# Causal multi-query attention, two layer norms and a top-2 expert layer

A Trainium2 kernel in raw Bass, and a series of changes to it. Each change is traced through the code, then its result is given.

The kernel runs B = 2 sequences, each in NG = 4 blocks of 512 tokens, with one hand-written program per engine and counted semaphores between them. PE projects queries, keys and values, scores 128 by 128 tiles for 16 heads into three PSUM slots and multiplies by the values; ACT exponentiates each tile into one of five `prob` buffers. Pool masks the diagonal tiles, and DVE and Pool add a query row's tiles by column ranges into `psum_k[q % 2]`, while `top[q % 2]` holds first the context and then the row sums. Before a block, `judge` compares squared norms with a threshold, and `guard` then either runs `row_maxima` on DVE or skips it. Setup staging views reuse the bytes of loop buffers, `ow_raw` those of `psum_k[0]`, so setup reads must come before the loop's first writes to those bytes.

## The inputs

The reference program's inputs, by name, type and shape:

~~~text
L0_attn_x: float32 [2, 2048, 512]
L0_attn_Wqkv_w: float32 [576, 512]
L0_attn_Wqkv_b: float32 [576]
L0_attn_out_w: float32 [512, 512]
L0_attn_out_b: float32 [512]
L0_ffn_router_w: float32 [8, 512]
L0_ffn_w1: float32 [8, 512, 128]
L0_ffn_w2: float32 [8, 128, 512]
L0_ffn_w3: float32 [8, 512, 128]
~~~

## The kernel

This version passes the check below. Parts that the changes do not touch are left out, as marked.

~~~python
from contextlib import ExitStack, nullcontext
import concourse.bass as bass
from concourse import mybir
F32, F32R, BF16, U32 = mybir.dt.float32, mybir.dt.float32r, mybir.dt.bfloat16, mybir.dt.uint32
ACT, ALU, AX = mybir.ActivationFunctionType, mybir.AluOpType, mybir.AxisListType.X
P = 128
B, S, D = 2, 2048, 512
H, HD = 16, 32
E, FF = 8, 128
EPS = 1e-5
SCALE = HD ** -0.5
BT = 512
NG = S // BT
DC = D // P
TB = BT // P
NQ = S // P
HC = P // HD
HJ = H // HC
W = H * P
HW = W // 2
PAIR = 2 * P
NP = 5
LAG = 2
CLAG = 2
DLAG = 4
DLAG0 = 3
BOUND = -1.0
BOUND_KV = 1e9
EARLY, LATE = range(5), range(5, E)
VCOLS = 1344
TILES = [(q, k) for q in range(NQ) for k in [q] + list(range(q))]
FIRST = [TILES.index((q, q)) for q in range(NQ)]
LAST = [FIRST[q] + q for q in range(NQ)]
NT = len(TILES)
ADDS = NT - NQ
PV_ORDER = [t for q in range(NQ) for t in
            ([FIRST[q] + 1, FIRST[q]] + list(range(FIRST[q] + 2, LAST[q] + 1)) if q % TB
             else range(FIRST[q], LAST[q] + 1))]
def denominators_at(t):
    return [q for q in range(NQ) if LAST[q] + (DLAG0 if q < TB else DLAG) == t]
def adds_until(t):
    return t - TILES[t][0] if t != FIRST[TILES[t][0]] else t - TILES[t][0] + 1
CHUNKS = [[(c, min(BT, (q + 1) * P - c)) for c in range(0, (q + 1) * P, BT)] for q in range(NQ)]
BLOCK_MAXIMA = [sum(H * len(CHUNKS[q]) for q in range(TB * g, TB * (g + 1))) for g in range(NG)]
def build(nc, xT, x, wqkvT, bq, bvk, owT, ob, rT, w1, w2, w3, out):
    ctx = ExitStack()
    with ctx:
        def sb(name, shape, dt=F32):
            return ctx.enter_context(nc.sbuf_tensor(name, shape, dt))
        def sem(name):
            return ctx.enter_context(nc.semaphore(name))
        wq_hi = sb("wq_hi", [P, DC, D + 2 * HD], F32R)
        wq_lo = sb("wq_lo", [P, DC, D + 2 * HD], F32R)
        ow_hi = sb("ow_hi", [P, DC, D], F32R)
        ow_lo = sb("ow_lo", [P, DC, D], F32R)
        rT_sb = sb("rT_sb", [P, DC, HD])
        fold_sel = sb("fold_sel", [P, E])
        w1_sb = sb("w1_sb", [P, E, DC, FF], BF16)
        w3_sb = sb("w3_sb", [P, E, DC, FF], BF16)
        w2_sb = sb("w2_sb", [P, E, D], BF16)
        bq_sb = sb("bq_sb", [P, DC])
        bvk_sb = sb("bvk_sb", [2 * HD, 1])
        ob_sb = sb("ob_sb", [P, D])
        ident = sb("ident", [P, P])
        ones = sb("ones", [P, HD])
        iota8 = sb("iota8", [P, E])
        mhalf = sb("mhalf", [P, TB])
        pick = sb("pick", [P, E], F32R)
        q_hi = sb("q_hi", [P, HJ, BT], F32R)
        q_lo = sb("q_lo", [P, HJ, BT], F32R)
        k_st = sb("k_st", [P, S], F32R)
        v_sb = sb("v_sb", [P, NQ, HD])
        q_st = [sb(f"q_st{i}", [P, H, PAIR], F32R) for i in range(2)]
        prob = [sb(f"prob{i}", [P, W]) for i in range(NP)]
        psum_k = [sb(f"psum_k{i}", [P, W]) for i in range(2)]
        rden = sb("rden", [P, BT])
        ctxn = sb("ctxn", [P, HJ, BT])
        head_pick = sb("head_pick", [P, HC], BF16)
        ones_b = sb("ones_b", [HD, 1], BF16)
        norms = sb("norms", [P, 2])
        top_norms = sb("top_norms", [P, 2])
        kv_top = sb("kv_top", [P, 1])
        verdict = sb("verdict", [P, 3])
        no_shift = sb("no_shift", [P, 1], mybir.dt.int32)
        causal_min = sb("causal_min", [P, P])
        chunk_max = sb("chunk_max", [P, NG])
        row_max = sb("row_max", [P, TB, H])
        minus_max = sb("minus_max", [P, TB, H])
        res = [sb(f"res{i}", [P, TB, D]) for i in range(2)]
        stats = sb("stats", [P, TB, 6])
        mv = sb("mv", [P, TB, 2])
        rstd = sb("rstd", [P, TB])
        rsc = sb("rsc", [P, TB, E])
        top8 = sb("top8", [P, TB, E])
        tidx = sb("tidx", [P, TB, E], U32)
        tix = sb("tix", [P, TB, 2])
        dtop = sb("dtop", [P, TB])
        etop = sb("etop", [P, TB])
        den2 = sb("den2", [P, TB])
        wtop = sb("wtop", [P, TB, 2])
        g01 = sb("g01", [P, TB, 2, E])
        gate = sb("gate", [P, TB, E])
# ... lines 103 to 120 left out
        sc = ctx.enter_context(nc.psum_tensor("sc", [P, 3, 2, 512], F32))
        LOW = [sc[:, i // 2, i % 2, :] for i in range(6)]
        top = [ctx.enter_context(nc.psum_tensor(f"bank{i}", [P, 512], F32)) for i in (6, 7)]
# ... lines 124 to 127 left out
        ow_high = sem("ow_high")
        ow_low = sem("ow_low")
        weights_in = sem("weights_in")
        experts_in = sem("experts_in")
        const_step = sem("const_step")
        consts_ready = sem("consts_ready")
        pick_ready = sem("pick_ready")
        rT_cleared = sem("rT_cleared")
        xT_in = sem("xT_in")
# ... lines 137 to 196 left out
        GAIN = {
# ... lines 198 to 214 left out
        def count(b, s, n):
            assert n > 0, (s, n)
            return b * GAIN[s] + n
        def if_more(eng, b, g):
            return eng.If(b < B - 1) if g + 1 == NG else nullcontext()
        def gate_bank(e):
            return top[(e + 1) % 2]
        def q_bank(g, j):
            return LOW[j - 2] if g == 0 and j >= 2 else top[j % 2][:, :]
        def free_slot(g):
            return (2 * FIRST[TB * (g + 1) % NQ] + 2) % 3
        def early_down(g):
            return free_slot(g) == 5 % 3
        def down_bank(g, t):
            return LOW[2 * free_slot(g) + t] if t < 2 else top[t - 2][:, :]
# ... lines 230 to 234 left out
            def load_x(seq, g):
                sp.dma_start(res[g % 2][:, :, :], x[seq, (g % NG) * BT:(g % NG + 1) * BT, :]
                             .rearrange("(t p) d -> p t d", p=P)).then_inc(res_in[g % 2], 16)
            def stack_queries(b, g):
                sp.wait_ge(low_out, count(b, low_out, 5 * (g + 1)))
                for half in range(2):
                    for c in range(HC):
                        for part in range(4):
                            src = (q_hi, q_hi, q_lo, q_lo)[part]
                            sp.dma_start(
                                q_st[half][part * HD:(part + 1) * HD, c * HJ:(c + 1) * HJ, :].bitcast(F32),
                                src[c * HD:(c + 1) * HD, :, half * PAIR:(half + 1) * PAIR].bitcast(F32),
                            ).then_inc(stack_in[half][c], 16)
# ... lines 248 to 251 left out
                def sequence_of(g):
                    return b if g < NG else nc.s_assert_within(
                        b + 1, 1, B - 1, skip_runtime_bounds_check_because="if_more is around it")
                def load_xT(g):
                    sp.dma_start(xT_raw[g % 2], xT[sequence_of(g), :, (g % NG) * BT:(g % NG + 1) * BT]
                                 .rearrange("(c p) t -> p c t", p=P)).then_inc(xT_in, 16)
                def store(g):
                    for t in range(TB):
                        sp.wait_ge(out_ready, count(b, out_ready, TB * g + t + 1))
                        sp.sem_inc(waited_apart, 1)
                        row = g * BT + t * P
                        sp.dma_start(out[b, row:row + P, :], res[g % 2][:, t, :]).then_inc(stored[g % 2], 16)
                for g in range(NG):
                    if g:
                        store(g - 1)
                    with if_more(sp, b, g):
                        if g:
                            sp.wait_ge(stored[(g + 1) % 2], count(b, stored[(g + 1) % 2], 16 * TB * ((g + 1) // 2)))
                            sp.sem_inc(waited_apart, 1)
                        load_xT(g + 1)
                        sp.wait_ge(xT_low, count(b, xT_low, g + 1))
                        sp.sem_inc(waited_apart, 1)
                        load_x(sequence_of(g + 1), g + 1)
                        stack_queries(b, g + 1)
                store(NG - 1)
                sp.wait_ge(stored[(NG - 1) % 2], count(b, stored[(NG - 1) % 2], GAIN[stored[(NG - 1) % 2]]))
                sp.sem_inc(waited_apart, 1)
            sp.wait_ge(stored[0], B * GAIN[stored[0]])
            sp.wait_ge(stored[1], B * GAIN[stored[1]])
        @block.gpsimd
        def _(pool):
            steps = [0]
            def step(ins):
                steps[0] += 1
                ins.then_inc(const_step, 1)
                pool.wait_ge(const_step, steps[0])
            nc.gpsimd.memset(rT_sb[:, :, :], 0.0).then_inc(rT_cleared, 1)
            step(nc.gpsimd.memset(ident[:, :], 0.0))
            step(nc.gpsimd.affine_select(out=ident[:, :], in_=ident[:, :], compare_op=ALU.not_equal, fill=1.0,
                                         base=0, pattern=[[-1, P]], channel_multiplier=1))
            step(nc.gpsimd.memset(pick_f, 0.0))
            for off in (0, E):
                step(nc.gpsimd.affine_select(out=pick_f, in_=pick_f, compare_op=ALU.not_equal,
                                             fill=1.0, base=-off, pattern=[[-1, E]],
                                             channel_multiplier=1))
            for e in range(E):
                step(nc.gpsimd.memset(iota8[:, e:e + 1], float(e)))
            step(nc.gpsimd.memset(ones[:, :], 1.0))
            step(nc.gpsimd.memset(ones_b[:, :], 1.0))
            step(nc.gpsimd.memset(kv_top[:, :], 0.0))
            step(nc.gpsimd.memset(head_pick[:, :], 1.0))
            step(nc.gpsimd.affine_select(out=head_pick[:, :], in_=head_pick[:, :], compare_op=ALU.is_ge, fill=0.0,
                                         base=0, pattern=[[-HD, HC]], channel_multiplier=1))
            step(nc.gpsimd.affine_select(out=head_pick[:, :], in_=head_pick[:, :], compare_op=ALU.is_ge, fill=0.0,
                                         base=HD - 1, pattern=[[HD, HC]], channel_multiplier=-1))
            step(nc.gpsimd.memset(causal_min[:, :], 3e38))
            step(nc.gpsimd.affine_select(out=causal_min[:, :], in_=causal_min[:, :], compare_op=ALU.is_ge,
                                         fill=-3e38, base=0, pattern=[[-1, P]], channel_multiplier=1))
            step(nc.gpsimd.memset(mhalf[:, :], -0.5))
            step(nc.gpsimd.memset(ghl[:, :, :], 0.0))
            step(nc.gpsimd.memset(fold_sel[:, :], 0.0))
            for c in range(HC):
                step(nc.gpsimd.affine_select(out=fold_sel[:, :], in_=fold_sel[:, :], compare_op=ALU.not_equal,
                                             fill=1.0, base=-c * HD, pattern=[[-1, E]], channel_multiplier=1))
            nc.gpsimd.memset(rden[:, :], 0.0).then_inc(consts_ready, 1)
            pool.wait_ge(first_in[DC - 1], 2 * 16)
            for dst, src in ((w1_sb, w1), (w3_sb, w3)):
                for c in range(DC):
                    pool.dma_start(dst[:, :, c, :], src[:, c * P:(c + 1) * P, :].rearrange("e p f -> p e f")).then_inc(experts_in, 16)
            pool.dma_start(w2_sb[:, :, :], w2.rearrange("e f d -> f e d")).then_inc(experts_in, 16)
            def top_of_norms(b, g):
                pool.wait_ge(norms_ready, count(b, norms_ready, g + 1))
                pool.sem_inc(waited_apart, 1)
                nc.gpsimd.partition_all_reduce(top_norms[:, :], norms[:, :], P,
                                               bass.bass_isa.ReduceOp.max).then_inc(top_ready, 1)
            top_of_norms(0, 0)
            pool.wait_ge(weights_in, 3 * 16)
            pool.wait_ge(ow_low, 1)
            with pool.Fori(0, B) as b:
                def mask(q):
                    t = FIRST[q]
                    for half in range(2):
                        pool.wait_ge(exped, count(b, exped, 2 * t + half + 1))
                        pool.sem_inc(waited_apart, 1)
                        tile = prob[t % NP][:, half * HW:(half + 1) * HW].rearrange("p (h q) -> p h q", h=H // 2)
                        nc.gpsimd.affine_select(out=tile, in_=tile, compare_op=ALU.is_ge, fill=0.0, base=0,
                                                pattern=[[0, H // 2], [1, P]], channel_multiplier=-1).then_inc(masked, 1)
                def add(t):
                    q, _ = TILES[t]
                    acc, cols = psum_k[q % 2], slice(VCOLS, W)
                    pool.wait_ge(exped, count(b, exped, 2 * (t + 1)))
                    first = prob[(t - 1) % NP] if t - 1 == FIRST[q] else acc
                    if t - 1 == FIRST[q]:
                        pool.wait_ge(masked, count(b, masked, 2 * (q + 1)))
                        if q >= 3:
                            pool.wait_ge(summed, count(b, summed, q - 1))
                    else:
                        pool.wait_ge(add_g, count(b, add_g, adds_until(t) - 1))
                    nc.gpsimd.tensor_tensor(out=acc[:, cols], in0=first[:, cols],
                                            in1=prob[t % NP][:, cols], op=ALU.add).then_inc(add_g, 1)
                def add_bias(g, t):
                    pool.wait_ge(res_in[g % 2], count(b, res_in[g % 2], 16 * (g // 2 + 1)))
                    nc.gpsimd.tensor_tensor(out=res[g % 2][:, t, :], in0=res[g % 2][:, t, :],
                                            in1=ob_sb[:, :], op=ALU.add).then_inc(biased, 1)
                def make_rstd(n):
                    pool.wait_ge(mv_ready, count(b, mv_ready, n))
                    pool.sem_inc(waited_apart, 1)
                    nc.gpsimd.tensor_scalar(rstd[:, :], mv[:, :, 1], EPS, None, ALU.add).then_inc(eps_in, 1)
                    pool.wait_ge(eps_in, count(b, eps_in, n))
                    nc.gpsimd.tensor_tensor(out=rstd[:, :], in0=rstd[:, :], in1=mhalf[:, :],
                                            op=ALU.pow).then_inc(rstd_ready, 1)
                for g in range(NG):
                    for q in range(TB * g, TB * (g + 1)):
                        mask(q)
                        if q == TB * g and g:
                            make_rstd(2 * g)
                        if q % TB and q > 1:
                            add(LAST[q - 1])
                        for t in range(FIRST[q] + 1, LAST[q] + (q % TB == TB - 1)):
                            add(t)
                        for t in ([0], [1], [2, 3], [])[q % TB]:
                            add_bias(g, t)
                    with if_more(pool, b, g):
                        pool.wait_ge(xT_high, count(b, xT_high, g + 1))
                        nc.gpsimd.tensor_tensor(out=xT_lo, in0=xT_raw[(g + 1) % 2],
                                                in1=xT_hi.bitcast(F32), op=ALU.subtract).then_inc(xT_low, 1)
                    make_rstd(2 * g + 1)
                    with if_more(pool, b, g):
                        top_of_norms(b, g + 1)
                make_rstd(2 * NG)
        @block.scalar
        def _(act):
            for c in range(DC):
                act.dma_start(wq_raw[c], wqkvT[c * P:(c + 1) * P, :]).then_inc(first_in[c], 16)
            act.dma_start(bq_sb[:, :], bq).then_inc(biases_in, 16)
            act.dma_start(bvk_sb[:, :], bvk).then_inc(biases_in, 16)
            act.wait_ge(rT_cleared, 1)
            nc.scalar.activation(etop[:, :], rT_sb[:, 0, E:E + TB], ACT.Copy)
            for c in range(DC):
                act.wait_ge(first_in[c], 2 * 16)
                nc.scalar.activation(wq_hi[:, c, :], wq_raw[c], ACT.Copy).then_inc(first_high, 1)
                nc.scalar.activation(xT_hi[:, c, :], xT_raw[0][:, c, :], ACT.Copy).then_inc(first_high, 1)
            act.dma_start(rT_sb[:, :, 0:E], rT.rearrange("(c p) e -> p c e", p=P)).then_inc(weights_in, 16)
            act.dma_start(ob_sb[:, :], ob.rearrange("(a n) -> a n", a=1).broadcast_to([P, D])).then_inc(weights_in, 16)
            act.dma_start(ow_raw, owT.rearrange("(c p) e -> p c e", p=P)).then_inc(weights_in, 16)
            act.wait_ge(biases_in, 2 * 16)
            def split_high_k(b, g):
                act.wait_ge(projected, count(b, projected, 5 * g + 1))
                cols = slice((g % NG) * BT, (g % NG + 1) * BT)
                nc.scalar.activation(vT_sb[:, :], LOW[4][0:HD, :], ACT.Identity, bias=bvk_sb[0:HD, :])
                for part in (0, 2):
                    last = nc.scalar.activation(k_st[part * HD:(part + 1) * HD, cols], LOW[4][HD:2 * HD, :],
                                                ACT.Identity, bias=bvk_sb[HD:2 * HD, :])
                last.then_inc(high_out, 1)
            def square_kv(b, g):
                cols = slice((g % NG) * BT, (g % NG + 1) * BT)
                if g:
                    act.wait_ge(normed, count(b, normed, g))
                act.wait_ge(high_out, count(b, high_out, 5 * g + 1))
                nc.scalar.activation(squares_kv[:, 0, :], vT_sb[:, :], ACT.Square)
                nc.scalar.activation(squares_kv[:, 1, :], k_st[0:HD, cols].bitcast(F32), ACT.Square)
            def split_high_q(b, g, j):
                act.wait_ge(projected, count(b, projected, 5 * g + 2 + j))
                nc.scalar.activation(q_hi[:, j, :], q_bank(g, j), ACT.Identity,
                                     bias=bq_sb[:, j:j + 1]).then_inc(high_out, 1)
            def square_q(b, g, j):
                act.wait_ge(high_out, count(b, high_out, 5 * g + 2 + j))
                ins = nc.scalar.activation(squares[:, j, :], q_hi[:, j, :].bitcast(F32), ACT.Square)
                if j == HJ - 1:
                    ins.then_inc(squared, 1)
# ... lines 422 to 430 left out
            act.wait_ge(const_step, 6)
            nc.scalar.activation(pick[:, :], pick_f, ACT.Copy).then_inc(pick_ready, 1)
            nc.scalar.activation(gT[:, :], rden[:, :], ACT.Copy).then_inc(pick_ready, 1)
            act.wait_ge(pick_ready, 2)
            with act.Fori(0, B) as b:
                def exp_tile(t):
# ... lines 437 to 447 left out
                    for half in range(2):
                        act.wait_ge(scored, count(b, scored, 2 * t + half + 1))
                        nc.scalar.activation(prob[t % NP][:, half * HW:(half + 1) * HW],
                                             sc[:, (2 * t + half) % 3, :, :].rearrange("p m n -> p (m n)"), ACT.Exp,
                                             scale=SCALE).then_inc(exped, 1)
                def split_high_context(g, t):
                    if t % 2 == 0:
                        for c in range(HC):
                            arrived = stack_in[t // 2][c]
                            act.wait_ge(arrived, count(b, arrived, 64 * (g + 1)))
                    act.wait_ge(ctx_out, count(b, ctx_out, TB * g + t + 1))
                    toks = slice(t * P, (t + 1) * P)
                    nc.scalar.activation(ctx_hi[:, :, toks], ctxn[:, :, toks], ACT.Copy).then_inc(ctx_high, 1)
                def split_high_x(g):
                    act.wait_ge(xT_in, count(b, xT_in, 16 * g))
                    nc.scalar.activation(xT_hi, xT_raw[g % 2], ACT.Copy).then_inc(xT_high, 1)
                def keep_x1Tb(g):
                    for t in range(TB):
                        act.wait_ge(x1T_ready, count(b, x1T_ready, TB * g + t + 1))
                        nc.scalar.activation(x1Tb[:, :, t * P:(t + 1) * P], x1T[:, :, t * P:(t + 1) * P],
                                             ACT.Copy).then_inc(x1Tb_ready, 1)
# ... lines 469 to 476 left out
                        if e == 2:
                            act.wait_ge(gates_turned, count(b, gates_turned, g + 1))
                            nc.scalar.activation(gT[0:2 * E, :], top[0][0:2 * E, :], ACT.Copy).then_inc(gT_ready, 1)
                for g in range(NG):
                    t1 = LAST[TB * g + TB - 1]
                    for t in range(FIRST[TB * g], t1 + 1):
                        exp_tile(t)
                        if t == t1 - 1:
                            split_high_context(g, 0)
                    split_high_context(g, 1)
                    with if_more(act, b, g):
                        split_high_x(g + 1)
                    split_high_context(g, 2)
                    split_high_context(g, TB - 1)
                    with if_more(act, b, g):
                        split_high_k(b, g + 1)
                        square_kv(b, g + 1)
                        for j in range(3):
                            split_high_q(b, g + 1, j)
                            square_q(b, g + 1, j)
                    keep_x1Tb(g)
                    with if_more(act, b, g):
                        split_high_q(b, g + 1, 3)
                        square_q(b, g + 1, 3)
                    finish(g)
        @block.vector
        def _(dve):
            for c in range(DC):
                dve.wait_ge(first_high, 2 * c + 1)
                nc.vector.tensor_tensor(wq_lo[:, c, :], wq_raw[c], wq_hi[:, c, :].bitcast(F32),
                                        ALU.subtract).then_inc(first_low, 1)
                dve.wait_ge(first_high, 2 * c + 2)
                nc.vector.tensor_tensor(xT_lo[:, c, :], xT_raw[0][:, c, :], xT_hi[:, c, :].bitcast(F32),
                                        ALU.subtract).then_inc(first_low, 1)
            dve.wait_ge(consts_ready, 1)
            dve.wait_ge(biases_in, 2 * 16)
            def split_low_k(b, g):
                cols = slice((g % NG) * BT, (g % NG + 1) * BT)
                dve.wait_ge(high_out, count(b, high_out, 5 * g + 1))
                for part in (1, 3):
                    last = nc.vector.scalar_tensor_tensor(
                        out=k_st[part * HD:(part + 1) * HD, cols], in0=LOW[4][HD:2 * HD, :],
                        scalar=bvk_sb[HD:2 * HD, :], in1=k_st[0:HD, cols].bitcast(F32),
                        op0=ALU.add, op1=ALU.subtract)
                last.then_inc(low_out, 1)
            def split_low_q(b, g, j):
                dve.wait_ge(high_out, count(b, high_out, 5 * g + 2 + j))
                nc.vector.scalar_tensor_tensor(
                    out=q_lo[:, j, :], in0=q_bank(g, j), scalar=bq_sb[:, j:j + 1],
                    in1=q_hi[:, j, :].bitcast(F32), op0=ALU.add, op1=ALU.subtract).then_inc(low_out, 1)
            def keep_v(b, g):
                dve.wait_ge(vT_turned, count(b, vT_turned, g + 1))
                nc.vector.tensor_copy(v_sb[:, TB * (g % NG):TB * (g % NG + 1), :],
                                      LOW[5][:, 0:TB * HD].rearrange("p (t d) -> p t d", t=TB)).then_inc(v_ready, 1)
            def fold_norms(b, g):
                dve.wait_ge(normed, count(b, normed, g + 1))
                if g:
                    dve.wait_ge(top_ready, count(b, top_ready, g))
                    dve.sem_inc(waited_apart, 1)
                src = LOW[5]
                nc.vector.reduce_max(norms[:, 0:1], src[:, 0:TB * H], AX)
                nc.vector.reduce_max(norms[:, 1:2], src[:, TB * H:TB * (H + 1)], AX).then_inc(norms_ready, 1)
            def judge(b, g):
                done = [4 * g]
                def guard_link(ins):
                    done[0] += 1
                    ins.then_inc(guard_step, 1)
                    dve.wait_ge(guard_step, count(b, guard_step, done[0]))
                    dve.sem_inc(waited_apart, 1)
                dve.wait_ge(top_ready, count(b, top_ready, g + 1))
                if g % NG:
                    guard_link(nc.vector.tensor_tensor(kv_top[:, :], kv_top[:, :], top_norms[:, 1:2], ALU.max))
                else:
                    guard_link(nc.vector.tensor_copy(kv_top[:, :], top_norms[:, 1:2]))
                guard_link(nc.vector.tensor_tensor(verdict[:, 0:1], kv_top[:, :], top_norms[:, 0:1], ALU.mult))
                guard_link(nc.vector.tensor_scalar(verdict[:, 1:2], verdict[:, 0:1], -1.0, None, ALU.is_le))
                guard_link(nc.vector.tensor_scalar(verdict[:, 2:3], kv_top[:, :], BOUND_KV ** 2, None, ALU.is_le))
                nc.vector.tensor_tensor(no_shift[:, :], verdict[:, 1:2], verdict[:, 2:3],
                                        ALU.mult).then_inc(verdict_ready, 1)
            split_low_k(0, 0)
            keep_v(0, 0)
            for j in range(HJ):
                split_low_q(0, 0, j)
            fold_norms(0, 0)
            judge(0, 0)
            dve.wait_ge(ow_high, 1)
            nc.vector.tensor_tensor(ow_lo[:, :, :], ow_raw, ow_hi[:, :, :].bitcast(F32),
                                    ALU.subtract).then_inc(ow_low, 1)
            dve.wait_ge(pick_ready, 2)
            with dve.Fori(0, B) as b:
                steps = [0]
                def step(ins):
                    steps[0] += 1
                    ins.then_inc(v_step, 1)
                    dve.wait_ge(v_step, count(b, v_step, steps[0]))
                    dve.sem_inc(waited_apart, 1)
                def add(t):
                    q, _ = TILES[t]
                    acc = psum_k[q % 2]
                    dve.wait_ge(exped, count(b, exped, 2 * (t + 1)))
                    first = prob[(t - 1) % NP] if t - 1 == FIRST[q] else acc
                    if t - 1 == FIRST[q]:
                        dve.wait_ge(masked, count(b, masked, 2 * (q + 1)))
                        if q >= 3:
                            dve.wait_ge(summed, count(b, summed, q - 1))
                    else:
                        dve.wait_ge(add_v, count(b, add_v, adds_until(t) - 1))
                    nc.vector.tensor_tensor(acc[:, 0:VCOLS], first[:, 0:VCOLS], prob[t % NP][:, 0:VCOLS],
                                            ALU.add).then_inc(add_v, 1)
                def row_maxima(g):
                    n, done = sum(BLOCK_MAXIMA[:g]), [sum(map(max_steps, range(g)))]
                    def max_link(ins):
                        done[0] += 1
                        ins.then_inc(max_step, 1)
                        dve.wait_ge(max_step, count(b, max_step, done[0]))
                        dve.sem_inc(waited_apart, 1)
                    for q in range(TB * g, TB * (g + 1)):
                        for h in range(H):
                            for i, (start, width) in enumerate(CHUNKS[q]):
                                n += 1
                                dve.wait_ge(max_scored, count(b, max_scored, n))
                                src = LOW[(n - 1) % 4]
                                if i == len(CHUNKS[q]) - 1:
                                    if width > P:
                                        nc.vector.tensor_copy(rden[:, 0:width - P], src[:, 0:width - P])
                                    max_link(nc.vector.tensor_tensor(rden[:, width - P:width], src[:, width - P:width],
                                                                     causal_min[:, :], ALU.min))
                                    src = rden
                                ins = nc.vector.reduce_max(chunk_max[:, i:i + 1], src[:, 0:width], AX)
                                ins.then_inc(max_read, 1)
                                dve.wait_ge(max_read, count(b, max_read, n))
                                dve.sem_inc(waited_apart, 1)
                            max_link(nc.vector.reduce_max(row_max[:, q % TB, h:h + 1],
                                                          chunk_max[:, 0:len(CHUNKS[q])], AX))
                    nc.vector.tensor_scalar(minus_max[:, :, :], row_max[:, :, :], -1.0, None,
                                            ALU.mult).then_inc(max_ready, 1)
                    assert done[0] == sum(map(max_steps, range(g + 1)))
                def guard(g):
                    dve.wait_ge(verdict_ready, count(b, verdict_ready, g + 1))
                    dve.sem_inc(waited_apart, 1)
                    with dve.If(dve.value_load(no_shift[0:1, 0:1]) == 1):
                        dve.sem_inc(max_read, BLOCK_MAXIMA[g])
                        dve.sem_inc(max_step, max_steps(g))
                        dve.sem_inc(max_ready, 1)
                    with dve.Else():
                        row_maxima(g)
                def copy_context(q):
                    dve.wait_ge(pv_done, count(b, pv_done, LAST[q] + 1))
                    at = (q % TB) * P
                    nc.vector.tensor_copy(ctxn[:, :, at:at + P],
                                          top[q % 2][:, :].rearrange("p (j q) -> p j q", j=HJ)).then_inc(ctx_copied, 1)
                def normalise_context(q):
                    if q:
                        dve.wait_ge(ctx_out, count(b, ctx_out, q))
                    dve.wait_ge(summed, count(b, summed, q + 1))
                    nc.vector.reciprocal(rden[:, :], top[q % 2][:, :]).then_inc(rden_ready, 1)
                    dve.wait_ge(rden_ready, count(b, rden_ready, q + 1))
                    at = (q % TB) * P
                    nc.vector.tensor_tensor(ctxn[:, :, at:at + P], ctxn[:, :, at:at + P],
                                            rden[:, :].rearrange("p (j q) -> p j q", j=HJ),
                                            ALU.mult).then_inc(ctx_out, 1)
                def split_low_context(g, t):
                    dve.wait_ge(ctx_high, count(b, ctx_high, TB * g + t + 1))
                    toks = slice(t * P, (t + 1) * P)
                    nc.vector.tensor_tensor(ctx_lo[:, :, toks], ctxn[:, :, toks],
                                            ctx_hi[:, :, toks].bitcast(F32), ALU.subtract).then_inc(ctx_low, 1)
                def residual(g, t, src, done):
                    r = res[g % 2][:, t, :]
                    ins = nc.vector.tensor_tensor(r, src, r, ALU.add)
                    ins.then_inc(done, 1)
                    dve.wait_ge(done, count(b, done, TB * g + t + 1))
                    step(nc.vector.bn_stats(stats[:, t, :], r))
                    return nc.vector.bn_aggr(mv[:, t, :], stats[:, t, :])
                def normalise(g, n, done):
                    dve.wait_ge(rstd_ready, count(b, rstd_ready, n))
                    for t in range(TB):
                        r = res[g % 2][:, t, :]
                        nc.vector.tensor_scalar(r, r, mv[:, t, 0:1], rstd[:, t:t + 1],
                                                ALU.subtract, ALU.mult).then_inc(done, 1)
# ... lines 656 to 678 left out
                def route(g):
# ... lines 680 to 693 left out
                    dve.wait_ge(etop_ready, count(b, etop_ready, g + 1))
                    step(nc.vector.tensor_scalar(den2[:, :], etop[:, :], 1.0, None, ALU.add))
                    step(nc.vector.reciprocal(wtop[:, :, 0], den2[:, :]))
                    step(nc.vector.tensor_tensor(wtop[:, :, 1], etop[:, :], wtop[:, :, 0], ALU.mult))
# ... lines 698 to 708 left out
                def times_linear(g, e):
                    dve.wait_ge(silu_done, count(b, silu_done, E * g + e + 1))
                    nc.vector.tensor_tensor(prod[e % 4], LOW[2 * (e % 3) + 1], silu[e % 4], ALU.mult).then_inc(prod_done, 1)
# ... lines 712 to 723 left out
                def finish_experts(g):
                    for t in range(TB):
                        dve.wait_ge(down_done, count(b, down_done, TB * g + t + 1))
                        last = residual(g, t, down_bank(g, t), resid2)
                    last.then_inc(mv_ready, 1)
                    normalise(g, 2 * g + 2, out_ready)
                for g in range(NG):
# ... lines 731 to 734 left out
                    for t in range(t0, t1 + 1):
                        if t > t1 - 2:
                            split_low_context(g, t - t1 + 1)
                        if t != FIRST[TILES[t][0]]:
                            add(t)
                        if t - CLAG >= t0 and t - CLAG in LAST:
                            copy_context(LAST.index(t - CLAG))
                        for q in denominators_at(t):
                            if q >= TB * g:
# ... lines 744 to 754 left out
        def _(pe):
            def product(dst, stationary, moving, c, cols):
                for n, (i, j) in enumerate(((0, 0), (1, 0), (0, 1))):
                    last = nc.tensor.matmul(dst, stationary[i][:, c, cols], moving[j][:, c, :],
                                            start=(c == 0 and n == 0), stop=(c == DC - 1 and n == 2))
                return last
            def project_kv(b, g):
                pe.wait_ge(xT_low, count(b, xT_low, g))
                for c in range(DC):
                    last = product(LOW[4][0:2 * HD, :], (wq_hi, wq_lo), (xT_hi, xT_lo), c, slice(D, D + 2 * HD))
                last.then_inc(projected, 1)
            def project_q(b, g, j):
                if j >= 2:
                    pe.wait_ge(low_out, count(b, low_out, 5 * g + j))
                else:
                    pe.wait_ge(rden_ready, count(b, rden_ready, TB * g - 1 + j))
                for c in range(DC):
                    last = product(q_bank(g, j), (wq_hi, wq_lo), (xT_hi, xT_lo), c, slice(j * P, (j + 1) * P))
                last.then_inc(projected, 1)
            def turn_v(b, g):
                pe.wait_ge(high_out, count(b, high_out, 5 * g + 1))
                pe.sem_inc(waited_apart, 1)
                for t in range(TB):
                    last = nc.tensor.transpose(LOW[5][:, t * HD:(t + 1) * HD],
                                               vT_sb[:, t * P:(t + 1) * P], ident[0:HD, 0:HD])
                last.then_inc(vT_turned, 1)
# ... lines 781 to 804 left out
            with pe.Fori(0, B) as b:
# ... lines 806 to 884 left out
                def attend_tiles(g, shift):
                    t0, t1 = FIRST[TB * g], LAST[TB * g + TB - 1]
                    for t in range(t0, t1 + 1):
                        scores(t, g, shift)
                        if t == t0 and g:
                            finish_experts(g - 1)
                        if t - LAG >= t0:
                            times_values(PV_ORDER[t - LAG])
                        for q in denominators_at(t):
                            if q >= TB * g:
                                denominators(q)
                    for t in range(t1 - LAG + 1, t1 + 1):
                        times_values(PV_ORDER[t])
                def project_out(g, t):
                    pe.wait_ge(ctx_low, count(b, ctx_low, TB * g + t + 1))
                    for c in range(DC):
                        last = product(LOW[t], (ctx_hi, ctx_lo), (ow_hi, ow_lo), c, slice(t * P, (t + 1) * P))
                    last.then_inc(outproj, 1)
                def turn_x1(g):
                    for t in range(TB):
                        pe.wait_ge(x1_ready, count(b, x1_ready, TB * g + t + 1))
                        for c in range(DC):
                            last = nc.tensor.transpose(LOW[t][:, c * P:(c + 1) * P],
                                                       res[g % 2][:, t, c * P:(c + 1) * P], ident[:, :])
                        last.then_inc(x1_turned, 1)
                def finish_attention(g):
                    if g == 0:
                        pe.wait_ge(ow_low, 1)
                    project_out(g, 0)
                    project_out(g, 1)
# ... lines 915 to 927 left out
                def route(g):
# ... lines 929 to 932 left out
                    if g == 0:
                        pe.wait_ge(weights_in, 3 * 16)
                        pe.wait_ge(experts_in, (2 * DC + 1) * 16)
                        pe.wait_ge(pick_ready, 2)
                    for c in range(DC):
                        last = nc.tensor.matmul(top[0][c * HD:(c + 1) * HD, :], rT_sb[:, c, :], x1T[:, c, :],
# ... lines 939 to 950 left out
                def up(g, e):
                    if e >= 3:
                        pe.wait_ge(prod_done, count(b, prod_done, E * g + e - 2))
                    for n, w in enumerate((w1_sb, w3_sb)):
                        for c in range(DC):
                            last = nc.tensor.matmul(LOW[2 * (e % 3) + n], w[:, e, c, :], x1Tb[:, c, :],
                                                    start=(c == 0), stop=(c == DC - 1))
                    last.then_inc(up_done, 1)
                def gate_rows(g, e):
                    if e >= 2:
                        pe.wait_ge(h_done, count(b, h_done, E * g + e - 1))
                    nc.tensor.matmul(gate_bank(e)[:, :], pick[:, e:e + 1].broadcast_to([P, P]), gT[:, :], start=True, stop=True).then_inc(gate_done, 1)
                def down(g, t, experts):
                    for e in experts:
                        if t == 0:
                            pe.wait_ge(h_done, count(b, h_done, E * g + e + 1))
                        last = nc.tensor.matmul(down_bank(g, t), hT[:, e, t * P:(t + 1) * P], w2_sb[:, e, :],
                                                start=(e == 0), stop=(e == E - 1))
                    if experts[-1] == E - 1:
                        last.then_inc(down_done, 1)
# ... lines 971 to 996 left out
                def finish_experts(g):
                    for t in range(TB):
                        down(g, t, LATE if t < 2 and early_down(g) else range(E))
# ... lines 1000 to 1005 left out
V_STEPS = NG * (2 * TB + 11)
def max_steps(g):
    return 2 * H * TB
def kernel(L0_attn_x, L0_attn_Wqkv_w, L0_attn_Wqkv_b, L0_attn_out_w, L0_attn_out_b,
# ... lines 1010 to 1030 left out
    args = {n: nc.dram_tensor(f"in_{n}", a.shape, mybir.dt.from_np(a.dtype), kind="ExternalInput").ap()
            for n, a in arrays.items()}
    out = nc.dram_tensor("out_x", (B, S, D), F32, kind="ExternalOutput").ap()
# ... lines 1034 to 1037 left out
~~~

## The check

Each version is built for the chip and then run in the instruction-level simulator with its race detector on. The run must end, and the outputs must be finite and agree with the reference within bounds. A version can fail by a data race (a PSUM bank conflict among them), a semaphore race, a deadlock, NaN or inf, wrong values, a read of memory that it has not written, or a refusal by the build. The simulator fills memory that was never written with NaN and refuses most reads of bytes that still belong to an earlier tile.

## Change 1, to the kernel above

~~~diff
--- before.py
+++ after.py
@@ -326,7 +326,6 @@
                                                bass.bass_isa.ReduceOp.max).then_inc(top_ready, 1)
             top_of_norms(0, 0)
             pool.wait_ge(weights_in, 3 * 16)
-            pool.wait_ge(ow_low, 1)
             with pool.Fori(0, B) as b:
                 def mask(q):
                     t = FIRST[q]
~~~

The change removes Pool's wait on `ow_low` that stood just before its batch loop. Two things are to be checked: whether every Pool write in the loop to bytes that `ow_raw` may share comes after DVE's subtraction into `ow_lo` has read them, and whether the waits Pool keeps, such as `exped` and `masked`, carry that order by themselves.

`judge` tests the norm product with `ALU.is_le` against -1.0. A product of squared norms is not negative, so `no_shift` is 0 and `guard` always runs `row_maxima`. DVE, a strict FIFO, issues it after the subtraction into `ow_lo`. Block 0 takes 64 maxima from `LOW[(n - 1) % 4]`; these four banks are two of the three `sc` slots that score tiles overwrite. The block ends by writing `minus_max` with `max_ready`. `ACT.Exp` carries only `scale=SCALE` and no bias, so the shift enters through PE's `scores`, which therefore follow `row_maxima` and with it the read of `ow_raw`.

Pool's first loop instruction is `mask(0)`, held until `exped` is 1. That increment needs `scored` 1, hence `scores(0)`. Every later Pool write stands behind this wait: `add(2)` needs `exped` 6, and `add(4)`, the first into `psum_k[0]`, needs `exped` 10 and `masked` 6. DVE's own `add(4)` follows its `max_step` waits. The chain subtraction, maxima, scores, exponentials, Pool is complete without `ow_low`.

Verdict: it passes the check.

Result: the version passed the check.

## Change 2, on top of change 1

This one passes the check and is taken as given; a later change starts from it.

~~~diff
--- before.py
+++ after.py
@@ -24,7 +24,7 @@
 CLAG = 2
 DLAG = 4
 DLAG0 = 3
-BOUND = -1.0
+BOUND = 60.0
 BOUND_KV = 1e9
 EARLY, LATE = range(5), range(5, E)
 VCOLS = 1344
@@ -548,7 +548,7 @@
                 else:
                     guard_link(nc.vector.tensor_copy(kv_top[:, :], top_norms[:, 1:2]))
                 guard_link(nc.vector.tensor_tensor(verdict[:, 0:1], kv_top[:, :], top_norms[:, 0:1], ALU.mult))
-                guard_link(nc.vector.tensor_scalar(verdict[:, 1:2], verdict[:, 0:1], -1.0, None, ALU.is_le))
+                guard_link(nc.vector.tensor_scalar(verdict[:, 1:2], verdict[:, 0:1], (BOUND / SCALE) ** 2, None, ALU.is_le))
                 guard_link(nc.vector.tensor_scalar(verdict[:, 2:3], kv_top[:, :], BOUND_KV ** 2, None, ALU.is_le))
                 nc.vector.tensor_tensor(no_shift[:, :], verdict[:, 1:2], verdict[:, 2:3],
                                         ALU.mult).then_inc(verdict_ready, 1)
@@ -561,7 +561,6 @@
             dve.wait_ge(ow_high, 1)
             nc.vector.tensor_tensor(ow_lo[:, :, :], ow_raw, ow_hi[:, :, :].bitcast(F32),
                                     ALU.subtract).then_inc(ow_low, 1)
-            dve.wait_ge(pick_ready, 2)
             with dve.Fori(0, B) as b:
                 steps = [0]
                 def step(ins):
~~~

## Change 3, to the kernel above

~~~diff
--- before.py
+++ after.py
@@ -24,7 +24,7 @@
 CLAG = 2
 DLAG = 4
 DLAG0 = 3
-BOUND = -1.0
+BOUND = 45.0
 BOUND_KV = 1e9
 EARLY, LATE = range(5), range(5, E)
 VCOLS = 1344
@@ -549,7 +549,7 @@
                 else:
                     guard_link(nc.vector.tensor_copy(kv_top[:, :], top_norms[:, 1:2]))
                 guard_link(nc.vector.tensor_tensor(verdict[:, 0:1], kv_top[:, :], top_norms[:, 0:1], ALU.mult))
-                guard_link(nc.vector.tensor_scalar(verdict[:, 1:2], verdict[:, 0:1], -1.0, None, ALU.is_le))
+                guard_link(nc.vector.tensor_scalar(verdict[:, 1:2], verdict[:, 0:1], (BOUND / SCALE) ** 2, None, ALU.is_le))
                 guard_link(nc.vector.tensor_scalar(verdict[:, 2:3], kv_top[:, :], BOUND_KV ** 2, None, ALU.is_le))
                 nc.vector.tensor_tensor(no_shift[:, :], verdict[:, 1:2], verdict[:, 2:3],
                                         ALU.mult).then_inc(verdict_ready, 1)
~~~

The change sets `BOUND` to 45 and makes `judge` compare the norm product with `(BOUND / SCALE) ** 2` instead of -1.0. Two things are to be checked: whether the skip branch of `guard` leaves `max_read`, `max_step` and `max_ready` at the counts later waits expect, and whether unshifted exponentials in `prob` and their sums stay finite and accurate.

The skip branch adds `BLOCK_MAXIMA[g]` to `max_read`, `max_steps(g)` to `max_step` and 1 to `max_ready`. `row_maxima(g)` raises `max_read` once per chunk: 16 heads, 4 query tiles and g + 1 chunks make 64(g + 1), which is `BLOCK_MAXIMA[g]`. It calls `max_link` twice per head and tile, 2 * 16 * 4 = 128, which is `max_steps(g)`, and raises `max_ready` once. Both branches leave equal counts, so a later block may take either. The waits on `ow_low` and `pick_ready` before the loops stay, ordering the setup reads on both.

`(45 / SCALE) ** 2` is 64800. With |q|²|k|² at or below it, a scaled score lies within ±45. `kv_top` keeps the maximum over earlier blocks, so old keys are covered. An exponential is at most 3.5e19 and a sum of 2048 at most 7.2e22; `BOUND_KV` keeps values to 1e9, so the context stays below 7.2e31. The smallest term is 2.9e-20, a normal fp32, so the quotient keeps its accuracy. Larger products still take the maxima.

Verdict: it passes the check.

Result: the version passed the check.

## Change 4, on top of change 2

~~~diff
--- before.py
+++ after.py
@@ -20,10 +20,10 @@
 HW = W // 2
 PAIR = 2 * P
 NP = 5
-LAG = 2
-CLAG = 2
-DLAG = 4
-DLAG0 = 3
+LAG = 3
+CLAG = 3
+DLAG = 5
+DLAG0 = 4
 BOUND = 60.0
 BOUND_KV = 1e9
 EARLY, LATE = range(5), range(5, E)
~~~

The change raises `LAG`, `CLAG`, `DLAG` and `DLAG0` by one each and leaves the waits as they are. Two things are to be checked: whether `exp_tile` refills a `prob[t % NP]` slot only after the later `times_values` and `denominators` have read it, with no circular wait, and whether Pool's loop writes, without an `ow_low` wait, follow DVE's read of `ow_raw`.

Tile t - 5 is multiplied by PE step t - 1, ahead of `scores(t)`, and `denominators(0)` at step 4 precedes `scores(5)`; DVE's copies lead PE's denominators by at least a step. The five slots suffice and no circle closes.

`ow_raw`, 2048 words a row, shares `psum_k[0]`, whose first loop write is `add(4)`. The version it starts from has no `pick_ready` wait on DVE, so it holds only with `guard` skipping block 0; `BOUND` is unchanged. The skip's `sem_inc` calls are sequencer work and, with no DVE wait on `ow_low` before them, do not prove the subtraction complete. After the subtraction, DVE raises `ow_low`, `add_v` from `add(2)` and `ctx_copied` from `copy_context(0)`. Pool does not wait on `ow_low`, and PE does so only in `finish_attention`. `denominators(0)`, which needs `ctx_copied`, moves from step 3 to 4, behind `scores(4)`; `denominators(1)` is at step 6. Hence `exped` 10 and `masked` 6, all that DVE's `add(4)` waits for, carry nothing from the subtraction.

By the Trainium skill's PSUM page VectorE is strict FIFO, so DVE's own write is queued behind the read on the chip; the check wants a semaphore. Pool's `add(4)`, queued behind `mask(2)` and `add(2)`, lacks even that.

Verdict: it fails with a data race.

Result: the version failed with a data race.

~~~text
RaceCondition: Single-core race (core 0)
WRITE(psum_k0) without proper synchronization with prior op READ(psum_k0) which is DVE instruction #23, but this WRITE is only synchronized with DVE instructions through #22.
Prior Instruction I-4297 : DVE TensorTensor wait:S[ow_high]>=1 out=[dt.float32r@ow_lo_set:[[2048, 128], [1, 2048]]] in=[dt.float32@psum_k0_set:[[2048, 128], [1, 2048]], dt.float32@ow_hi_set:[[2048, 128], [1, 2048]]] op=AluOpType.subtract  update:S[ow_low]++1
Current Instruction I-5418 : DVE TensorTensor wait:S[masked]>=R[DVE_tmp_5415] out=[dt.float32@psum_k0_set:[[2048, 128], [1, 1344]]] in=[dt.float32@prob3_set:[[2048, 128], [1, 1344]], dt.float32@prob4_set:[[2048, 128], [1, 1344]]] op=AluOpType.add  update:S[add_v]++1
~~~
